# A change to a kernel

A Trainium2 kernel in raw Bass. Each change is traced through the code before it is run; then its result is given, and at the end why.

## The inputs

The reference program's inputs, by name, type and shape:

~~~text
L0_attn_x: float32 [8, 512, 256]
L0_attn_w_gate: float32 [256, 4]
L0_attn_w_q: float32 [256, 128]
L0_attn_w_k: float32 [4, 256, 128]
L0_attn_w_v: float32 [4, 256, 256]
L0_attn_w_gk1: float32 [4, 256, 16]
L0_attn_w_gk2: float32 [4, 16, 128]
L0_attn_b_gk: float32 [4, 128]
L0_attn_w_ks: float32 [256, 128]
L0_attn_w_vs: float32 [256, 256]
L0_attn_w_gk1s: float32 [256, 16]
L0_attn_w_gk2s: float32 [16, 128]
L0_attn_b_gks: float32 [128]
L0_attn_w_g: float32 [256, 256]
L0_attn_w_o: float32 [256, 256]
L0_attn_norm_w: float32 [64]
L0_ffn_Ws: float32 [256, 8]
L0_ffn_bs: float32 [8]
L0_ffn_W1: float32 [8, 256, 1024]
L0_ffn_b1: float32 [8, 1024]
L0_ffn_W2: float32 [8, 1024, 256]
L0_ffn_b2: float32 [8, 256]
~~~

## The kernel

This version passes the check below. Parts that the changes do not touch are left out, as marked.

~~~python
from contextlib import ExitStack
from itertools import product
import concourse.bass as bass
from concourse import mybir
F32 = mybir.dt.float32
BF16 = mybir.dt.bfloat16
F16 = mybir.dt.float16
I32 = mybir.dt.int32
ALU = mybir.AluOpType
ACT = mybir.ActivationFunctionType
AX = mybir.AxisListType
P = 128
B, S, D = 8, 512, 256
NT = B * S // P
TB = S // P
NH, HDK, HDV = 4, 32, 64
M, CAP = 4, 256
# ... lines 18 to 20 left out
CH = 64
NCH = S // CH
NSH = B
NG = NSH + B * M * CAP // S
# ... lines 25 to 48 left out
def half(c, h):
    at = c if h < 2 else 1 - c
    return slice(CH * at, CH * at + CH)
def routed(g):
    return FIRST <= g < NG - 1
def step_of(s, first):
    b, odd = divmod(s - first, 2)
    return b if not odd and 0 <= b < B else None
def build(nc, x, w_gate, w_q, w_k, w_v, w_gk1, w_gk2, b_gk, w_ks, w_vs, w_gk1s, w_gk2s, b_gks, w_g, w_o,
# ... lines 58 to 64 left out
    with ExitStack() as ctx:
# ... lines 66 to 71 left out
        attn = ctx.enter_context(nc.psum_tensor("attn", [P, 4, 512], F32))
        flat = [ctx.enter_context(nc.psum_tensor(f"bank{i}", [P, 512], F32)) for i in range(4, 8)]
        bank = [attn[:, i, :] for i in range(4)] + [t[:, :] for t in flat]
# ... lines 75 to 77 left out
        after = sb("after", [P, P])
# ... lines 79 to 145 left out
        eq = dv("eq", [P, S])
        ek = dv("ek", [P, S])
        fe = dv("fe", [P, 2, NCH])
        qd = dv("qd", [P, S])
        kd = dv("kd", [P, S])
        kt = dv("kt", [P, TB, P])
        vv = dv("vv", [P, 2, TB, D])
        am = dv("am", [P, NH, TB, CH])
        vst = dv("vst", [P, NCH, HDV])
        tst = dv("tst", [P, NCH, HDV])
# ... lines 156 to 234 left out
        d_z = sem("d_z"); d_k = sem("d_k"); d_q = sem("d_q"); d_v = sem("d_v")
        d_y = sem("d_y"); d_soft = sem("d_soft"); d_g = sem("d_g")
        d_scan = sem("d_scan"); d_lo = sem("d_lo"); d_dec = sem("d_dec")
        d_f = sem("d_f"); d_ek = sem("d_ek"); d_eq = sem("d_eq"); d_kd = sem("d_kd"); d_qd = sem("d_qd")
        d_kp = sem("d_kp"); d_kt = sem("d_kt"); d_s = sem("d_s"); d_am = sem("d_am"); d_vs = sem("d_vs")
        d_u = sem("d_u"); d_chain = sem("d_chain"); d_t = sem("d_t"); d_o = sem("d_o"); d_ob = sem("d_ob")
# ... lines 241 to 245 left out
        f_on = sem("f_on"); f_on2 = sem("f_on2"); f_tp = sem("f_tp"); f_ont = sem("f_ont")
        f_y = sem("f_y"); f_x1 = sem("f_x1"); out_st = sems("out_st", 2)
        f_st = sem("f_st"); f_mv = sem("f_mv"); f_lnv = sem("f_lnv"); f_rstd = sem("f_rstd")
        f_shift = sem("f_shift"); f_xn2 = sem("f_xn2"); xp_st = sem("xp_st"); f_tp2 = sem("f_tp2"); f_xt2 = sem("f_xt2")
        f_l = sem("f_l"); f_l8 = sem("f_l8")
# ... lines 251 to 266 left out
        def _(pool):
# ... lines 268 to 272 left out
            def select(ap, pattern, base, mult, op=ALU.is_ge, fill=0.0):
                step(nc.gpsimd.affine_select(out=ap, in_=ap, compare_op=op, fill=fill, base=base,
                                             pattern=pattern, channel_multiplier=mult))
# ... lines 276 to 294 left out
            for c in range(2):
                select(causal[CH * c:CH * c + CH, :], [[1, CH]], 0, -1)
            rstd_a(3)
            step(nc.gpsimd.memset(rmask[:, :], 1.0))
            step(nc.gpsimd.memset(rmask[:, :].rearrange("p (c t) -> p c t", c=NCH)[:, :, CH // 2:CH // 2 + 1], 0.0))
            for h in range(2):
                step(nc.gpsimd.iota(ibuf[:, (B // 2) * h:(B // 2) * h + (B // 2), :, :],
                                    pattern=[[0, (B // 2)], [0, TB], [CAP, M]],
                                    base=CAP - 1, channel_multiplier=0))
# ... lines 304 to 312 left out
            for m in range(M):
                step(nc.gpsimd.memset(keyw[:, m:m + 1], float(M - m)))
            step(nc.gpsimd.memset(am[:, :, :, :], 0.0))
# ... lines 316 to 321 left out
            moves = list(product(range(TB), range(2)))
            def scatter(b, lo, hi):
                for j, k in moves[lo:hi]:
                    t = b * TB + j
                    nc.gpsimd.indirect_dma_start(
                        x_c[b], bass.IndirectOffsetOnAxis(sidx[:, k, t:t + 1], 0), xn[:, t, :], None,
                        bounds_check=MROWS - 1, oob_is_err=False).then_inc(scat[b % 2], 16)
            def gather_back(b, lo, hi):
                for j, k in moves[lo:hi]:
                    t = b * TB + j
                    nc.gpsimd.indirect_dma_start(
                        og[:, b % 2, k, j, :], None, o_m[b],
                        bass.IndirectOffsetOnAxis(gidx[:, k, t:t + 1], 0),
                        bounds_check=MROWS - 1, oob_is_err=False).then_inc(f_g[b % 2], 16)
            pool.wait_ge(r_idx, 4)
            pool.wait_ge(zero_st, 16 * B)
            def scatter_slot(b, s):
                if b >= 2:
                    pool.wait_ge(scat[b % 2], 16 * 2 * TB * (b // 2))
                pool.wait_ge(d_u, s)
                scatter(b, 0, 3)
                pool.wait_ge(d_o, s)
                scatter(b, 3, 6)
                pool.wait_ge(d_q, s + 1)
                scatter(b, 6, 8)
            def gather_slot(b, s):
                last = FIRST + 2 * b + 1
                pool.wait_ge(d_st[last % 2], 16 * (last // 2 + 1))
                pool.wait_ge(d_st[(last - 1) % 2], 16 * ((last - 1) // 2 + 1))
                if b >= 2:
                    pool.wait_ge(f_oa, b - 1)
                if b < LAST:
                    pool.wait_ge(d_u, s)
                    gather_back(b, 0, 3)
                    pool.wait_ge(d_o, s)
                    gather_back(b, 3, 6)
                    pool.wait_ge(d_q, s + 1)
                    gather_back(b, 6, 8)
                else:
                    pool.wait_ge(d_q, NG)
                    gather_back(b, 0, 2)
                    pool.wait_ge(d_u, NG)
                    gather_back(b, 2, 8)
            for b in range(LAST):
                scatter_slot(b, b + 3)
            pool.wait_ge(scat[0], 16 * 2 * TB * (B // 2))
# ... lines 368 to 388 left out
            for e in range(E):
# ... lines 390 to 393 left out
                for j in range(JT):
                    pool.wait_ge(e_ye, JT * e + j + 1)
                    nc.gpsimd.indirect_dma_start(
                        outf, bass.IndirectOffsetOnAxis(idxs[:, e, j:j + 1], 0), ye[:, e % 2, j, :], None,
                        bounds_check=B * S - 1, oob_is_err=True, compute_op=ALU.add).then_inc(e_st, 16)
            pool.wait_ge(e_st, 16 * JT * E)
        @block.sync
        def _(sp):
# ... lines 402 to 417 left out
            def clear_rooms(lo, hi):
                for b in range(lo, hi):
# ... lines 420 to 433 left out
            for h in range(2):
                sp.dma_start(nwc[HDV * h:HDV * h + HDV, :], norm_w.rearrange("(n a) -> n a", a=1)).then_inc(w_in2, 16)
# ... lines 436 to 450 left out
            def store_group(g):
                if g == NG - 1:
                    return
                sp.wait_ge(d_ob, g + 1)
                n = g - FIRST
                rows = o_m[n // 2][S * (n % 2):S * (n % 2) + S, :] if routed(g) else o_s[S * g:S * g + S, :]
# ... lines 457 to 474 left out
            def store_out(b):
                sp.wait_ge(f_x1, 2 * b + 2)
# ... lines 477 to 509 left out
            sp.wait_ge(d_v, 2 * NG)
# ... lines 511 to 523 left out
        def _(act):
# ... lines 525 to 570 left out
            def values(g, h):
                act.wait_ge(d_v, 2 * g + h + 1)
                if g >= 2:
                    act.wait_ge(d_o, g - 1)
                nc.scalar.activation(vv[:, g % 2, 2 * h:2 * h + 2, :],
                                     bank[7].rearrange("p (j d) -> p j d", j=2), ACT.Copy).then_inc(d_vs, 1)
# ... lines 577 to 585 left out
            def group_out(g):
                act.wait_ge(d_o, g + 1)
                if g >= 2:
                    act.wait_ge(d_st[g % 2], 16 * (g // 2))
                rows = ob[:, g % 2, :, :].rearrange("p j (h v) -> p h j v", h=NH)
                heads = attn[:, :, 0:TB * HDV].rearrange("p h (j v) -> p h j v", j=TB)
                nc.scalar.activation(rows[:, 0:2, :, :], heads[:, 0:2, :, :], ACT.Copy)
                for c in range(2):
                    ins = nc.scalar.activation(rows[CH * c:CH * c + CH, 2:4, :, :],
                                               heads[half(c, 2), 2:4, :, :], ACT.Copy)
                ins.then_inc(d_ob, 1)
            def keys_in(g):
                act.wait_ge(d_kp, g + 1)
                if g >= 1:
                    act.wait_ge(d_u, g)
                nc.scalar.activation(kt[:, :, :].rearrange("p j c -> p (j c)"), bank[5], ACT.Copy).then_inc(d_kt, 1)
            def decays(g):
                lo, hi = slice(0, CH // 2), slice(CH // 2, CH)
                chunks = lambda a: a.rearrange("p (c t) -> p c t", c=NCH)
                act.wait_ge(d_dec, g + 1)
                if g >= 2:
                    act.wait_ge(d_t, g - 1)
                nc.scalar.activation(fe[:, g % 2, 0:NCH - 1].unsqueeze(2),
                                     chunks(cum[:, :])[:, 1:NCH, CH // 2 - 1:CH // 2], ACT.Exp, scale=1.0 / GN)\
                    .then_inc(d_f, 1)
                if g >= 1:
                    act.wait_ge(d_kd, g)
                nc.scalar.activation(ek[:, :], dec[:, :], ACT.Exp, scale=-1.0 / GN).then_inc(d_ek, 1)
                if g >= 1:
                    act.wait_ge(d_qd, g)
                for half_, at in ((lo, dec), (hi, cum)):
                    ins = nc.scalar.activation(chunks(eq[:, :])[:, :, half_], chunks(at[:, :])[:, :, half_], ACT.Exp,
                                               scale=1.0 / GN)
                ins.then_inc(d_eq, 1)
            def squares(b):
                act.wait_ge(f_oa, b + 1)
                nc.scalar.activation(osq, oa, ACT.Square).then_inc(f_sq, 1)
            def head_rstd(b):
                act.wait_ge(f_hs, b + 1)
                nc.scalar.activation(hl[:, :], hs[:, :], ACT.Ln, bias=epst[:, 0:1], scale=1.0 / HDV)\
# ... lines 626 to 641 left out
            def out_t(b, at=(0, 1)):
                for k in range(2):
                    act.wait_ge(f_tp, 2 * b + k + 1)
                    nc.scalar.activation(ont[:, k, :], bank[at[k]], ACT.Copy).then_inc(f_ont, 1)
            def norm_t(b):
                for k in range(2):
                    act.wait_ge(f_tp2, 2 * b + k + 1)
                    nc.scalar.activation(xn2t[:, k, :], bank[2 + k], ACT.Copy).then_inc(f_xt2, 1)
# ... lines 650 to 655 left out
            def group_out_last():
                rows = ob[:, (NG - 1) % 2, :, :].rearrange("p j (h v) -> p h j v", h=NH)
                heads = attn[:, :, 0:TB * HDV].rearrange("p h (j v) -> p h j v", j=TB)
                act.wait_ge(d_o, NG)
                act.wait_ge(d_st[(NG - 1) % 2], 16 * ((NG - 1) // 2))
                for q in range(2):
                    j = slice(2 * q, 2 * q + 2)
                    nc.scalar.activation(rows[:, 0:2, j, :], heads[:, 0:2, j, :], ACT.Copy)
                    for c in range(2):
                        ins = nc.scalar.activation(rows[CH * c:CH * c + CH, 2:4, j, :],
                                                   heads[half(c, 2), 2:4, j, :], ACT.Copy)
                    ins.then_inc(d_ob, 1)
# ... lines 668 to 670 left out
            def head_rstd_half(h):
                at = slice(2 * NH * h, 2 * NH * h + 2 * NH)
                act.wait_ge(f_hs, LAST + h + 1)
                nc.scalar.activation(hl[:, at], hs[:, at], ACT.Ln, bias=epst[:, 0:1], scale=1.0 / HDV)\
                    .then_inc(f_hl, 1)
                act.wait_ge(f_hl, LAST + h + 1)
                nc.scalar.activation(hr[:, at], hl[:, at], ACT.Exp, scale=-0.5).then_inc(f_hr, 1)
            def row_rstd_half(h):
                at = slice(2 * h, 2 * h + 2)
                act.wait_ge(f_mv, LAST * TB + 2 * h + 2)
                nc.scalar.activation(lnv[:, at], mv[:, at, 1], ACT.Ln, bias=epst[:, 0:1]).then_inc(f_lnv, 1)
                act.wait_ge(f_lnv, LAST + h + 1)
                nc.scalar.activation(rstd[:, at], lnv[:, at], ACT.Exp, scale=-0.5).then_inc(f_rstd, 1)
# ... lines 684 to 687 left out
                                         bias=shift[:, j:j + 1], scale=rstd[:, j:j + 1]).then_inc(f_xn2, 1)
            def out_t_half(h):
                act.wait_ge(f_tp, 2 * LAST + h + 1)
                nc.scalar.activation(half_cols(ont, h), by_k(bank[h]), ACT.Copy).then_inc(f_ont, 1)
            def norm_t_half(h):
                act.wait_ge(f_tp2, 2 * LAST + h + 1)
                nc.scalar.activation(half_cols(xn2t_of[LAST], h), by_k(bank[2 + h]), ACT.Copy).then_inc(f_xt2, 1)
            softplus(0)
            decays(0)
            for s in range(NG):
                head, turn, route, stats = (step_of(s, f) for f in (11, 12, 15, 14))
                values(s, 0)
                if s + 1 < NG:
                    softplus(s + 1)
                if 1 <= s <= NG:
                    group_out(s - 1)
                if route is not None:
                    norm2(route)
                if head is not None:
                    squares(head)
                if turn is not None:
                    out_t(turn)
                if route is not None:
                    norm_t(route)
                if s < NG:
                    keys_in(s)
                    values(s, 1)
                if routed(s + 2):
                    rows_in(s + 2, 0)
                if s + 1 < NG:
                    decays(s + 1)
                if routed(s + 2):
                    rows_in(s + 2, 1)
                if head is not None:
                    head_rstd(head)
                if stats is not None:
                    row_rstd(stats)
            group_out_last()
            out_t(LAST - 1, (4, 7))
            row_rstd(LAST - 2)
            norm2(LAST - 2)
# ... lines 729 to 748 left out
            def rows_t(e, r):
                for k in range(2):
                    act.wait_ge(e_tp, 2 * e + k + 1)
                    nc.scalar.activation(xet[:, r, k, :], bank[k][:, :], ACT.Copy).then_inc(e_xt, 1)
            def e_slot(e, r, first, last, col):
                if not first:
                    act.wait_ge(e_y, JT * (e - 1))
                for f in range(FT):
# ... lines 757 to 759 left out
                    if f == 3 and not last:
                        rows_t(e + 1, 1 - r)
            rows_t(0, 0)
            for e in range(E):
                e_slot(e, e % 2, e < 2, e == E - 1, lambda f: slice(e * FT + f, e * FT + f + 1))
        @block.vector
        def _(dve):
            def stats_a(b):
# ... lines 768 to 775 left out
                nc.vector.tensor_scalar(vare[:, b % 2, :], mva[:, b % 2, :, 1], EPS, None, ALU.add).then_inc(a_var, 1)
            def norm_a(b):
                dve.wait_ge(a_rstd, b + 1)
                for j in range(TB):
                    nc.vector.tensor_scalar(xn[:, b * TB + j, :], xa[:, b % 4, j, :], mva[:, b % 2, j, 0:1],
                                            rstda[:, b % 2, j:j + 1], ALU.subtract, ALU.mult).then_inc(a_xn, 1)
# ... lines 782 to 806 left out
            def probabilities():
                dve.wait_ge(r_exp, 1)
                step(nc.vector.tensor_reduce(rs[1][:, :], rt[1][:, :, :], AX.X, ALU.add))
                step(nc.vector.reciprocal(rs[2][:, :], rs[1][:, :]))
                step(nc.vector.tensor_tensor(rt[2][:, :, :], rt[1][:, :, :], per_m(rs[2][:, :]), ALU.mult))
            def top(k):
# ... lines 813 to 816 left out
                step(nc.vector.tensor_tensor(rt[6][:, :, :], rt[3][:, :, :], keyb, ALU.mult))
                step(nc.vector.tensor_reduce(rs[5][:, :], rt[6][:, :, :], AX.X, ALU.max))
                step(nc.vector.tensor_tensor(pick[k][:, :, :], rt[6][:, :, :], per_m(rs[5][:, :]), ALU.is_equal))
                if k == 0:
                    step(nc.vector.scalar_tensor_tensor(rt[7][:, :, :], pick[0][:, :, :], -4.0, prob[:, :, :],
                                                        ALU.mult, ALU.add))
                else:
                    nc.vector.tensor_tensor(rt[8][:, :, :], pick[0][:, :, :], pick[1][:, :, :], ALU.add)\
                        .then_inc(r_rout, 1)
                    step(nc.vector.tensor_tensor(rs[6][:, :], value[0][:, :], value[1][:, :], ALU.add))
                    step(nc.vector.reciprocal(rs[7][:, :], rs[6][:, :]))
            def room():
                dve.wait_ge(r_suf, 1)
                suf = bank[4][:, 0:NT * M].rearrange("p (t m) -> p t m", m=M)
                step(nc.vector.tensor_scalar(rt[0][:, :, :], suf, float(CAP - 1), None, ALU.is_le))
# ... lines 832 to 834 left out
            def assign(k):
                step(nc.vector.tensor_tensor(rt[2][:, :, :], pick[k][:, :, :], rt[0][:, :, :], ALU.mult))
                step(nc.vector.tensor_reduce(rs[8][:, :], rt[2][:, :, :], AX.X, ALU.add))
                step(nc.vector.tensor_tensor(rt[3][:, :, :], rt[2][:, :, :], rt[1][:, :, :], ALU.mult))
                step(nc.vector.tensor_reduce(rs[9][:, :], rt[3][:, :, :], AX.X, ALU.add))
                step(nc.vector.tensor_tensor(rs[10][:, :], value[k][:, :], rs[7][:, :], ALU.mult))
                step(nc.vector.tensor_tensor(wt[:, k, :], rs[10][:, :], rs[8][:, :], ALU.mult))
                nc.vector.tensor_copy(gidx[:, k, :], rs[9][:, :]).then_inc(r_idx, 1)
                step(nc.vector.tensor_scalar(rs[10][:, :], rs[8][:, :], -OUT_OF_RANGE, OUT_OF_RANGE,
                                             ALU.mult, ALU.add))
                step(nc.vector.tensor_tensor(rs[11][:, :], rs[10][:, :], rs[9][:, :], ALU.add))
# ... lines 846 to 853 left out
            def gate_in(g):
                dve.wait_ge(d_z, g + 1)
                z = bank[4]
                if not routed(g):
                    ins = nc.vector.tensor_scalar(ybuf[:, :], z, bcol[:, SHARED:SHARED + 1], None, ALU.add)
                else:
                    m = pieces(g)[0][0]
                    ins = nc.vector.tensor_tensor(ybuf[:, :].rearrange("p (m t) -> p m t", m=2),
                                                  z.rearrange("p (m t) -> p m t", m=2),
                                                  bcol[:, m:m + 2].unsqueeze(2).to_broadcast([P, 2, CAP]), ALU.add)
                ins.then_inc(d_y, 1)
            def masked(g):
                dve.wait_ge(d_s, g + 1)
                if g >= 1:
                    dve.wait_ge(d_o, g)
                nc.vector.copy_predicated(
                    am[:, :, :, :],
                    causal[:, :].bitcast(I32).unsqueeze(1).unsqueeze(1).to_broadcast([P, NH, TB, CH]),
                    attn[:, :, 0:TB * CH].rearrange("p h (j t) -> p h j t", j=TB)).then_inc(d_am, 1)
            def gate_log(g):
                dve.wait_ge(d_soft, 3 * g + 3)
                nc.vector.scalar_tensor_tensor(ybuf[:, :], ybuf[:, :], 0.0, zln[:, :], ALU.min, ALU.subtract)\
                    .then_inc(d_g, 1)
            def states(g):
                dve.wait_ge(d_u, g + 1)
                dve.wait_ge(d_f, g + 1)
                heads = [lo // CH for _, lo, _ in pieces(g)]
                for c in range(NCH - 1):
                    u = bank[5 + c % 2][:, CH * (c // 2):CH * (c // 2) + CH]
# ... lines 883 to 886 left out
                    else:
                        chained(nc.vector.scalar_tensor_tensor(vst[:, c, :], vst[:, c - 1, :],
                                                               fe[:, g % 2, c - 1:c], u, ALU.mult, ALU.add))
                if g >= 1:
                    dve.wait_ge(d_o, g)
                nc.vector.tensor_tensor(tst[:, 1:NCH, :], vst[:, 0:NCH - 1, :],
                                        fe[:, g % 2, 0:NCH - 1].unsqueeze(2).to_broadcast([P, NCH - 1, HDV]),
                                        ALU.mult).then_inc(d_t, 1)
            def scan(g):
# ... lines 896 to 899 left out
                nc.vector.tensor_tensor_scan(cum[:, :], rmask[:, :], ybuf[:, :], 0.0, ALU.mult, ALU.add)\
                    .then_inc(d_scan, 1)
            def distances(g):
                lo, hi = slice(0, CH // 2), slice(CH // 2, CH)
# ... lines 904 to 906 left out
                mid = cum_c[:, :, CH // 2 - 1:CH // 2]
                nc.vector.tensor_tensor(dec_c[:, :, lo], cum_c[:, :, lo], mid.to_broadcast([P, NCH, CH // 2]),
                                        ALU.subtract).then_inc(d_lo, 1)
                nc.vector.tensor_scalar(dec_c[:, :, hi], cum_c[:, :, hi], -GATED, None, ALU.max)
                dve.wait_ge(d_lo, g + 1)
                nc.vector.tensor_scalar(dec_c[:, :, lo], dec_c[:, :, lo], GATED, None, ALU.min).then_inc(d_dec, 1)
            def decayed_keys(g):
                dve.wait_ge(d_ek, g + 1)
                dve.wait_ge(d_k, g + 1)
                if g >= 1:
                    dve.wait_ge(d_s, g)
                nc.vector.tensor_tensor(kd[:, :], bank[5], ek[:, :], ALU.mult).then_inc(d_kd, 1)
            def decayed_queries(g):
                dve.wait_ge(d_eq, g + 1)
                dve.wait_ge(d_q, g + 1)
                if g >= 1:
                    dve.wait_ge(d_o, g)
                nc.vector.scalar_tensor_tensor(qd[:, :], bank[6], float(HDK) ** -0.5, eq[:, :],
                                               ALU.mult, ALU.mult).then_inc(d_qd, 1)
            def head_weights():
                dve.wait_ge(w_in2, 16 * W_IN2)
                nc.vector.tensor_scalar(wo[:, :, :], wo[:, :, :], nwc[:, 0:1], None, ALU.mult).then_inc(wo_n, 1)
            def combine(b):
                dve.wait_ge(f_sh[b % 2], 16 * (b // 2 + 1))
                sh = osh[b % 2]
                dve.wait_ge(f_g[b % 2], 16 * 2 * TB * (b // 2 + 1))
                if b:
                    dve.wait_ge(f_tp, 2 * b)
                for j in range(TB):
                    t = b * TB + j
                    nc.vector.scalar_tensor_tensor(oa[:, j, :], og[:, b % 2, 0, j, :], wt[:, 0, t:t + 1],
                                                   sh[:, j, :], ALU.mult, ALU.add).then_inc(f_a0, 1)
                for j in range(TB):
                    t = b * TB + j
                    dve.wait_ge(f_a0, t + 1)
                    ins = nc.vector.scalar_tensor_tensor(oa[:, j, :], og[:, b % 2, 1, j, :], wt[:, 1, t:t + 1],
                                                         oa[:, j, :], ALU.mult, ALU.add)
                ins.then_inc(f_oa, 1)
            def head_squares(b):
                dve.wait_ge(f_sq, b + 1)
                nc.vector.tensor_reduce(hs[:, :], osq.rearrange("p j (h v) -> p (j h) v", h=NH),
                                        AX.X, ALU.add).then_inc(f_hs, 1)
            def gated(b):
                dve.wait_ge(f_hr, b + 1)
                nc.vector.tensor_tensor(on.rearrange("p j (h v) -> p (j h) v", h=NH),
                                        oa.rearrange("p j (h v) -> p (j h) v", h=NH),
                                        hr[:, :].unsqueeze(2).to_broadcast([P, TB * NH, HDV]), ALU.mult)\
                    .then_inc(f_on, 1)
                dve.wait_ge(f_on, b + 1)
                nc.vector.tensor_tensor(on2, on, gs[:, b * TB:b * TB + TB, :], ALU.mult).then_inc(f_on2, 1)
            def residual(b):
                dve.wait_ge(x_re[b % 2], 16 * (b // 2 + 1))
                for q in range(2):
                    dve.wait_ge(f_y, 2 * b + q + 1)
                    at = x1[:, b % 2, 2 * q:2 * q + 2, :]
                    nc.vector.tensor_tensor(at, bank[q if b < LAST - 1 else 5 + q].rearrange("p (j d) -> p j d", j=2), at, ALU.add)\
                        .then_inc(f_x1, 1)
            def row_stats(b):
                dve.wait_ge(f_x1, 2 * b + 2)
# ... lines 966 to 972 left out
            def norm_shift(b):
                dve.wait_ge(f_rstd, b + 1)
                nc.vector.scalar_tensor_tensor(shift[:, :], mv[:, :, 0], -1.0, rstd[:, :], ALU.mult, ALU.mult)\
                    .then_inc(f_shift, 1)
            def router(b):
                dve.wait_ge(f_l, b + 1)
                nc.vector.tensor_tensor(l8[:, b * TB:b * TB + TB, :],
                                        bank[2 if b < LAST - 3 else 4][:, 0:TB * E].rearrange("p (j e) -> p j e", e=E),
                                        bsb[:, :].unsqueeze(1).to_broadcast([P, TB, E]), ALU.add).then_inc(f_l8, 1)
            def combine_half(h):
                dve.wait_ge(d_ob, NG + h)
# ... lines 984 to 986 left out
                for j in (2 * h, 2 * h + 1):
                    t = LAST * TB + j
                    nc.vector.scalar_tensor_tensor(oa[:, j, :], og[:, LAST % 2, 0, j, :], wt[:, 0, t:t + 1],
                                                   ob[:, (NG - 1) % 2, j, :], ALU.mult, ALU.add).then_inc(f_a0, 1)
                for j in (2 * h, 2 * h + 1):
                    t = LAST * TB + j
                    dve.wait_ge(f_a0, t + 1)
                    ins = nc.vector.scalar_tensor_tensor(oa[:, j, :], og[:, LAST % 2, 1, j, :], wt[:, 1, t:t + 1],
                                                         oa[:, j, :], ALU.mult, ALU.add)
                ins.then_inc(f_oa, 1)
            def head_squares_half(h):
                dve.wait_ge(f_sq, LAST + h + 1)
                nc.vector.tensor_reduce(hs[:, 2 * NH * h:2 * NH * h + 2 * NH],
                                        osq[:, 2 * h:2 * h + 2, :].rearrange("p j (h v) -> p (j h) v", h=NH),
                                        AX.X, ALU.add).then_inc(f_hs, 1)
            def gated_half(h):
                at = slice(2 * h, 2 * h + 2)
                dve.wait_ge(f_hr, LAST + h + 1)
                nc.vector.tensor_tensor(on[:, at, :].rearrange("p j (h v) -> p (j h) v", h=NH),
                                        oa[:, at, :].rearrange("p j (h v) -> p (j h) v", h=NH),
                                        hr[:, 2 * NH * h:2 * NH * h + 2 * NH].unsqueeze(2)
                                        .to_broadcast([P, 2 * NH, HDV]), ALU.mult).then_inc(f_on, 1)
                dve.wait_ge(f_on, LAST + h + 1)
                t = LAST * TB + 2 * h
                nc.vector.tensor_tensor(on2[:, at, :], on[:, at, :], gs[:, t:t + 2, :], ALU.mult).then_inc(f_on2, 1)
            def residual_half(h):
# ... lines 1013 to 1015 left out
                at = x1[:, LAST % 2, 2 * h:2 * h + 2, :]
                nc.vector.tensor_tensor(at, bank[5 + h].rearrange("p (j d) -> p j d", j=2), at, ALU.add)\
                    .then_inc(f_x1, 1)
            def row_stats_half(h):
                dve.wait_ge(f_x1, 2 * LAST + h + 1)
# ... lines 1021 to 1026 left out
            def norm_shift_half(h):
                at = slice(2 * h, 2 * h + 2)
# ... lines 1029 to 1031 left out
            def router_half(h):
                dve.wait_ge(f_l, LAST + h + 1)
                t = LAST * TB + 2 * h
                nc.vector.tensor_tensor(l8[:, t:t + 2, :],
                                        bank[4 if h == 0 else 7][:, 0:2 * E].rearrange("p (j e) -> p j e", e=E),
                                        bsb[:, :].unsqueeze(1).to_broadcast([P, 2, E]), ALU.add).then_inc(f_l8, 1)
# ... lines 1038 to 1043 left out
            for s in range(NG):
                head, turn, out_, stats, shift_, logit = (step_of(s, f) for f in (11, 12, 13, 14, 15, 16))
# ... lines 1046 to 1123 left out
            dve.wait_ge(f_l8, B + 1)
# ... lines 1125 to 1142 left out
            def search(n, r):
# ... lines 1144 to 1160 left out
                nc.vector.scalar_tensor_tensor(add4[:, :], digit4[:, :], 1.0, steps[:, r, 0:1],
                                               ALU.mult, ALU.mult).then_inc(s_add, 1)
# ... lines 1163 to 1186 left out
            nc.vector.tensor_tensor(place[:, 0, :], place[:, 0, :], place[:, 2, :], ALU.add).then_inc(s_place, 1)
# ... lines 1188 to 1206 left out
            def token_list(q):
                dve.wait_ge(s_sel, q + 1)
                nc.vector.tensor_scalar(idxs[:, EG * q:EG * q + EG, :], attn[:, 0:EG, 8 * q:8 * q + JT], float(B * S // 2),
                                        None, ALU.add).then_inc(s_list, 1)
# ... lines 1211 to 1233 left out
            for e in range(E):
# ... lines 1235 to 1239 left out
                for j in range(JT):
# ... lines 1241 to 1249 left out
                    nc.vector.tensor_scalar(ye[:, r, j, :], yb[:, j, :], gcol[:, e, j:j + 1], None,
                                            ALU.mult).then_inc(e_ye, 1)
        @block.tensor
        def _(pe):
# ... lines 1254 to 1306 left out
            def mm(out_, l, r, a=True, z=True):
                return nc.tensor.matmul(out_, l, r, start=a, stop=z, skip_group_check=True)
            def columns(g, k, lo, hi):
                return xt[:, (g - FIRST) % 2, k, lo:hi] if routed(g) else xT[:, shared_batch(g), k, lo:hi]
            def channels(dst, w, g):
                for m, lo, hi in pieces(g):
                    for k in range(2):
                        ins = mm(dst[:, lo:hi], w(m)[:, k, :], columns(g, k, lo, hi), k == 0, k == 1)
                return ins
            def gate(g):
                if routed(g):
# ... lines 1318 to 1323 left out
            def keys(g):
                if g >= 1:
                    pe.wait_ge(d_t, g)
                channels(bank[5], lambda m: wk[:, m, :, :], g).then_inc(d_k, 1)
            def queries(g):
                if g >= 1:
                    pe.wait_ge(d_t, g)
                channels(bank[6], lambda m: wq[:, :, :], g).then_inc(d_q, 1)
            def values(g, h):
                if g or h:
                    pe.wait_ge(d_vs, 2 * g + h)
                for j in (2 * h, 2 * h + 1):
                    m = [p[0] for p in pieces(g) if p[1] <= P * j < p[2]][0]
                    for k in range(2):
                        ins = mm(bank[7][:, D * (j % 2):D * (j % 2) + D], columns(g, k, P * j, P * j + P),
                                 wv[:, m, k, :], k == 0, k == 1)
                ins.then_inc(d_v, 1)
            def rows_t(g, k):
                n = g - FIRST
                if k == 0:
                    pe.wait_ge(d_in[n % 2], 16 * (n // 2 + 1))
                    pe.wait_ge(d_y, g)
                else:
                    pe.wait_ge(d_xt, 2 * n + 1)
                for j in range(TB):
                    ins = nc.tensor.transpose(bank[4][:, P * j:P * j + P], xin[:, n % 2, j, P * k:P * k + P],
                                              ident[:, :])
                ins.then_inc(d_xp, 1)
            def keys_t(g):
                pe.wait_ge(d_kd, g + 1)
                for j in range(TB):
                    ins = nc.tensor.transpose(bank[5][:, P * j:P * j + P], kd[:, P * j:P * j + P], ident[:, :])
                ins.then_inc(d_kp, 1)
            def scores(g):
                pe.wait_ge(d_qd, g + 1)
                if g >= 1:
                    pe.wait_ge(d_ob, g)
                turn, out_, route, logit = (step_of(g, f) for f in (12, 13, 15, 16))
                if turn is not None:
                    pe.wait_ge(f_ont, 2 * turn + 2)
                if out_ is not None:
                    pe.wait_ge(f_x1, 2 * out_ + 2)
                if route is not None:
# ... lines 1367 to 1379 stand in the diff
                pe.wait_ge(d_qd, g + 1)
                pe.wait_ge(d_vs, 2 * g + 2)
                ends = [hi // CH - 1 for _, _, hi in pieces(g)]
                for j in range(TB):
                    for h in range(NH):
                        for c in range(2):
                            if 2 * j + c in ends:
                                continue
                            s = slice(CH * c, CH * c + CH)
                            r = slice(HDK * h, HDK * h + HDK)
                            ins = mm(bank[5 + c][r, CH * j:CH * j + CH], kt[s, j, r],
# ... lines 1391 to 1400 stand in the diff
                        if n in heads:
                            continue
# ... lines 1403 to 1417 stand in the diff
                pe.wait_ge(d_y, 3)
                cnt = bank[4][:, 0:NT * M]
                rflat = rt[8][:, :, :].rearrange("p t m -> p (t m)")
                nc.tensor.matmul(cnt, after[:, :], rflat, start=True, stop=False, skip_group_check=True)
                r4 = rflat.rearrange("p (b j m) -> p b j m", b=B, m=M)
                c4 = cnt.rearrange("p (b j m) -> p b j m", b=B, m=M)
                for d in range(1, TB):
                    ins = nc.tensor.matmul(c4[:, :, 0:TB - d, :], ones[:, :], r4[:, :, d:TB, :], start=False,
                                           stop=(d == TB - 1), skip_group_check=True)
                ins.then_inc(r_suf, 1)
            def turned(b, at=(0, 1)):
                pe.wait_ge(f_on2, b + 1)
                if b:
                    pe.wait_ge(f_x1, 2 * b)
                for k in range(2):
                    for j in range(TB):
                        ins = nc.tensor.transpose(bank[at[k]][:, P * j:P * j + P], on2[:, j, P * k:P * k + P],
                                                  ident[:, :])
                    ins.then_inc(f_tp, 1)
            def project(b, at=0):
# ... lines 1438 to 1440 left out
                pe.wait_ge(f_ont, 2 * b + 2)
                for j in range(TB):
                    for k in range(2):
                        ins = mm(bank[at + j // 2][:, D * (j % 2):D * (j % 2) + D], ont[:, k, P * j:P * j + P],
# ... lines 1445 to 1447 left out
            def norm_t(b):
                pe.wait_ge(f_xn2, b * TB + TB)
                if 1 <= b < LAST - 2:
                    pe.wait_ge(f_l8, b)
                if b >= 1:
                    pe.wait_ge(f_xt2, 2 * b)
# ... lines 1454 to 1458 left out
            def route(b, at=2):
                pe.wait_ge(f_xt2, 2 * b + 2)
                if b:
                    pe.wait_ge(f_l8, b)
                for j in range(TB):
                    for k in range(2):
                        ins = mm(bank[at][:, E * j:E * j + E], xn2t[:, k, P * j:P * j + P], wsb[:, k, :],
                                 k == 0, k == 1)
                ins.then_inc(f_l, 1)
            def turned_half(h):
                pe.wait_ge(f_on2, LAST + h + 1)
                pe.wait_ge(f_ont, 2 * LAST)
# ... lines 1471 to 1475 left out
            def project_half(h):
                pe.wait_ge(f_ont, 2 * LAST + h + 1)
                pe.wait_ge(f_x1, 2 * LAST)
                for j in range(2):
                    for k in range(2):
                        ins = mm(bank[5 + h][:, D * j:D * j + D], ont[:, k, P * (2 * h + j):P * (2 * h + j) + P],
                                 wo[:, k, :], k == 0, k == 1)
                ins.then_inc(f_y, 1)
            def norm_t_half(h):
                pe.wait_ge(f_xn2, LAST * TB + 2 * h + 2)
                pe.wait_ge(f_xt2, 2 * LAST)
# ... lines 1487 to 1491 left out
            def route_half(h):
                pe.wait_ge(f_xt2, 2 * LAST + h + 1)
                pe.wait_ge(f_l8, LAST)
                for j in range(2):
                    for k in range(2):
                        ins = mm(bank[4 if h == 0 else 7][:, E * j:E * j + E],
                                 xn2t_of[LAST][:, k, P * (2 * h + j):P * (2 * h + j) + P], wsb[:, k, :],
# ... lines 1499 to 1513 stand in the diff
                    turned(step_of(s, 12))
                if step_of(s, 13) is not None:
                    project(step_of(s, 13))
                if step_of(s, 15) is not None:
# ... lines 1518 to 1534 stand in the diff
            route(LAST - 3, 4)
            pe.wait_ge(d_ob, NG + 1)
            norm_t(LAST - 2)
            turned_half(0)
            turned_half(1)
            route(LAST - 2, 4)
# ... lines 1541 to 1543 left out
            route(LAST - 1, 4)
# ... lines 1545 to 1548 left out
            pe.wait_ge(f_l8, B + 1)
# ... lines 1550 to 1554 left out
            with pe.Fori(0, 15) as i:
                pe.wait_ge(s_cmp, i + 1)
                mm(bank[1][:, 0:3], same_b[:, :], reached[:, 0:3]).then_inc(s_cnt, 1)
            pe.wait_ge(s_incl, 2)
            pe.wait_ge(c_step, CONST_STEPS + 2)
            mm(bank[1][:, 4:6], below[:, :], incl[:, :, NT * E - 1:NT * E].rearrange("p k a -> p (k a)"), True, False)
            mm(bank[1][:, 5:6], same[:, :], incl[:, 0, NT * E - 1:NT * E], False, True).then_inc(s_offs, 1)
# ... lines 1562 to 1565 left out
            for q in range(2):
                e = slice(EG * q, EG * q + EG)
                pe.wait_ge(s_oh, q + 1)
                for t in range(NT):
                    ins = mm(bank[3 + q][:, 0:EG * LO], oha[:, e, :, t].rearrange("p e c -> p (e c)"),
# ... lines 1571 to 1573 left out
                for r in range(4):
                    for i in range(EG):
                        at = slice(32 * i, 32 * i + 32)
                        ins = mm(bank[i][32 * r:32 * r + 32, 8 * q:8 * q + JT], ident[at, at],
                                 cidx[at, q, :].rearrange("p (e j r) -> p e r j", e=EG, r=4)[:, i, r, :])
# ... lines 1579 to 1581 left out
            def rows_t(e):
                pe.wait_ge(e_x[e % 3], 16 * JT * (e // 3 + 1))
                if e >= 1:
                    pe.wait_ge(e_xt, 2 * e)
                if e >= 2:
                    pe.wait_ge(e_h, FT * (e - 1))
                for k in range(2):
                    for j in range(JT):
                        ins = nc.tensor.transpose(bank[k][:, P * j:P * j + P], xe[:, e % 3, j, P * k:P * k + P],
                                                  ident[:, :])
                    ins.then_inc(e_tp, 1)
            def hidden(e, r):
                pe.wait_ge(e_w[e % NW], 32 * (e // NW + 1))
                pe.wait_ge(e_xt, 2 * e + 2)
                for f in range(FT):
                    if e or f >= 4:
                        pe.wait_ge(e_gl, FT * e + f - 3)
                    for k in range(2):
                        ins = mm(bank[2 + f % 4][:, :], w1s[e % NW][:, k, P * f:P * f + P], xet[:, r, k, :],
                                 k == 0, k == 1)
                    ins.then_inc(e_h, 1)
                    if f == 3 and e + 1 < E:
                        rows_t(e + 1)
            def output(e, r):
                pe.wait_ge(e_gl, FT * e + FT)
                for j in range(JT):
# ... lines 1608 to 1610 left out
                    for f in range(FT):
                        ins = mm(bank[6 + j % 2][:, 0:D], ht[:, r, f, P * j:P * j + P], w2s[e % NW][:, f, :],
                                 f == 0, f == FT - 1)
                    ins.then_inc(e_y, 1)
            rows_t(0)
# ... lines 1616 to 1648 left out
~~~

## The check

Each version is built for the chip and then run in the instruction-level simulator with its race detector on. The run must end, and the outputs must be finite and agree with the reference within bounds. A version can fail by a data race, a semaphore race, a deadlock, NaN or inf, wrong values, a read of memory that it has not written, or a refusal by the build. The simulator fills memory that was never written with NaN and refuses most reads of bytes that still belong to an earlier tile. The race detector takes semaphore waits and drains, with what follows from them, as order. Queue order serves between TensorE's matmuls and transposes, except in the row-tile case below; on another engine it does not order a compute instruction's write after an earlier compute instruction's read, whatever the distance. It also counts as data races, when nothing orders them, two engines on one PSUM bank and 32-partition quadrant, reads included; two matmuls from different row tiles of one tiling mode into one bank and quadrant; and two Pool instructions in which different Q7 cores both read or both write the same 16 partitions, the cores being counted from each operand's start partition. A wait on an engine's compute instruction covers its earlier compute instructions. Most reads of SBUF or PSUM bytes last written under another tensor's name are refused, padding included.

## Change 1, to the kernel above

~~~diff
--- before.py
+++ after.py
@@ -1367,13 +1367,10 @@
                     pe.wait_ge(f_xt2, 2 * route + 2)
                 if logit is not None:
                     pe.wait_ge(f_l8, logit + 1)
-                for j, h, c, lo in product(range(TB), range(NH), range(2), range(2)):
-                    lo = lo * CH // 2
-                    s = slice(P * j + CH * c + lo, P * j + CH * c + lo + CH // 2)
-                    t = slice(P * j + CH * c + lo, P * j + CH * c + CH)
-                    to = slice(CH * c + lo, CH * c + lo + CH // 2)
+                for j, c, h in product(range(TB), range(2), range(NH)):
+                    t = slice(P * j + CH * c, P * j + CH * c + CH)
                     r = slice(HDK * h, HDK * h + HDK)
-                    ins = mm(bank[h][to, CH * j + lo:CH * j + CH], kd[r, s], qd[r, t])
+                    ins = mm(bank[h][CH * c:CH * c + CH, CH * j:CH * j + CH], kd[r, t], qd[r, t])
                 ins.then_inc(d_s, 1)
             def updates(g):
                 pe.wait_ge(d_kt, g + 1)
@@ -1391,10 +1388,15 @@
                                      vv[s, g % 2, j, HDV * h:HDV * h + HDV])
                 ins.then_inc(d_u, 1)
             def outputs(g):
+                pe.wait_ge(d_am, g + 1)
+                for j in range(TB):
+                    for i in range(2):
+                        for c, h in ((0, i), (1, 3 - i), (1, 1 - i), (0, 2 + i)):
+                            s = slice(CH * c, CH * c + CH)
+                            mm(bank[h][half(c, h), HDV * j:HDV * j + HDV], am[s, h, j, :],
+                               vv[s, g % 2, j, HDV * h:HDV * h + HDV], j == 0, False)
                 pe.wait_ge(d_t, g + 1)
-                pe.wait_ge(d_am, g + 1)
                 heads = [lo // CH for _, lo, _ in pieces(g)]
-                opened = set()
                 for j in range(TB):
                     for c in range(2):
                         n = 2 * j + c
@@ -1403,15 +1405,7 @@
                         t = slice(CH * n, CH * n + CH)
                         for h in range(NH):
                             r = slice(HDK * h, HDK * h + HDK)
-                            mm(bank[h][half(c, h), HDV * j:HDV * j + HDV], qd[r, t], tst[r, n, :],
-                               (c, h) not in opened, False)
-                            opened.add((c, h))
-                for j in range(TB):
-                    for i in range(2):
-                        for c, h in ((0, i), (1, 3 - i), (1, 1 - i), (0, 2 + i)):
-                            s = slice(CH * c, CH * c + CH)
-                            ins = mm(bank[h][half(c, h), HDV * j:HDV * j + HDV], am[s, h, j, :],
-                                     vv[s, g % 2, j, HDV * h:HDV * h + HDV], False, True)
+                            ins = mm(bank[h][half(c, h), HDV * j:HDV * j + HDV], qd[r, t], tst[r, n, :], False, True)
                 ins.then_inc(d_o, 1)
             def counts():
                 pe.wait_ge(r_rout, 1)
@@ -1499,15 +1493,16 @@
                                  k == 0, k == 1)
                 ins.then_inc(f_l, 1)
             gate(0)
+            values(0, 0)
             for s in range(NG):
-                values(s, 0)
+                if s >= 1:
+                    updates(s - 1)
                 if s + 1 < NG:
                     gate(s + 1)
                 if s >= 1:
                     outputs(s - 1)
-                if s < NG:
-                    keys(s)
-                    queries(s)
+                keys(s)
+                queries(s)
                 if s >= 1:
                     pe.wait_ge(d_ob, min(s, NG))
                 if step_of(s, 12) is not None:
@@ -1518,17 +1513,18 @@
                     norm_t(step_of(s, 15))
                 if step_of(s, 16) is not None:
                     route(step_of(s, 16))
-                if s < NG:
-                    keys_t(s)
-                    values(s, 1)
-                    if s == 1:
-                        counts()
-                    if routed(s + 2):
-                        rows_t(s + 2, 0)
-                    scores(s)
-                    if routed(s + 2):
-                        rows_t(s + 2, 1)
-                    updates(s)
+                keys_t(s)
+                values(s, 1)
+                if s == 1:
+                    counts()
+                if routed(s + 2):
+                    rows_t(s + 2, 0)
+                scores(s)
+                if routed(s + 2):
+                    rows_t(s + 2, 1)
+                if s + 1 < NG:
+                    values(s + 1, 0)
+            updates(NG - 1)
             outputs(NG - 1)
             turned(LAST - 1, (4, 7))
             project(LAST - 1, 5)
~~~

### Trace

**Step 1. Hunks in order.**
- Scores: 32-key blocks become full 64x64 blocks, `bank[h][CH*c:CH*c+CH, CH*j:CH*j+CH]` from `kd[r, t]`, `qd[r, t]`; banks 0-3, `d_s`.
- Outputs, first part: the `am`·`vv` products come first, with start `j == 0`, after `d_am`; the wait on `d_t` moves below them; `opened` goes.
- Outputs, second part: `qd`·`tst` comes second, start False, stop True; its last matmul carries `d_o`.
- Loop head: `values(0, 0)` is hoisted; `updates(s - 1)` opens iteration s (banks 5, 6, `d_u`).
- Loop tail: `values(s + 1, 0)` closes iteration s (bank 7, `d_v`); `updates(NG - 1)` follows the loop; the always true `if s < NG` guards go.

**Step 2. Scores: coverage and tiles.** For j=0, c=0, h=0 the write is bank 0, partitions 0-63, columns 0-63. For j=3, c=1, h=3 it is bank 3, partitions 64-127, columns 192-255. Together they cover the 256 columns that `masked` reads. K is 32 at row 32h and M is 64 at column 0 or 64, the same shapes that `qd[r, t]`, `tst[r, n, :]` already use in outputs. Bank h always receives row tile h in this mode, so no two row tiles of the mode meet in one bank and quadrant. `mm` defaults to start True and each block is written once; clearing bits of finished neighbours leaves their data, as the Trainium skill's PSUM page states.

**Step 3. Scores: the newly computed block.** The old code skipped keys 32-63 against queries 0-31. Is that block harmful? `rmask` is zero at column 32 of each chunk, so `cum` restarts there. For the low half `dec` is `cum - mid`, not negative, at most GATED; for the high half it is `cum`, at least -GATED. Thus `ek` is large for high keys and `eq` large for low queries, and their product may reach exp(2·GATED/GN). GATED, GN and the inputs are not printed, so overflow to inf is possible in principle but cannot be shown. Where would it go? `causal` is selected with base 0, multiplier -1 and pattern +1, so query minus key >= 0 is kept and this block is masked. `copy_predicated` into `am`, zeroed once by Pool, writes only where the predicate holds. No multiplication touches the discarded value, so neither inf nor NaN travels into `am`. An inf standing in PSUM remains a small residual doubt about what the check notices.

**Step 4. Outputs: who opens each region?** At j=0, i=0 the tuples are (0,0), (1,3), (1,1), (0,2). `half` gives bank 0 low, bank 3 low (1-c=0), bank 1 high, bank 2 high. At i=1 they are (0,1), (1,2), (1,0), (0,3): bank 1 low, bank 2 low, bank 0 high, bank 3 high. Each of the eight bank halves is opened exactly once. A start clears the bank over two quadrants; the other half has different quadrants. At j=1, 2, 3 start is False on columns 64j onward, whose bits the opener cleared, so these overwrite the old scores. At j=0 the columns are 0-63 and are written by the opener itself. No later start occurs in the group, so nothing is lost.

**Step 5. Outputs: the second product.** It adds at n = 2j+c outside `heads`, onto bits set by the first part: bank h, `half(c, h)`, columns 64j. That is the same address as the am product for (j, c, h), so intra and inter sums meet in the right place. A head chunk (n=0, and a second piece's first chunk) gets only the am part, which is the intended value. Its stop flag stays False. Does that matter? The PSUM page says `last_mm` has no observable effect, and `mm` sets `skip_group_check=True`; in `counts` the last j column also gets only a stop False write before `room` reads it. The order of two fp32 addends changes only rounding.

**Step 6. Row tiles in outputs.** The am products use 64-row tiles at 64c. In bank 0 low only c=0 occurs; in bank 3 low only c=1. Every bank half sees one c. The second part uses 32-row tiles, bank h with row h. The two parts differ in tiling mode, so the rule about row tiles of one mode is not met. PE matmuls complete in program order.

**Step 7. Waits of outputs.** `masked(g)` reads banks 0-3 and increments `d_am`; the first am matmul follows `pe.wait_ge(d_am, g + 1)`, so the bank reads and the `am` write are done. `vv` needs `d_vs` 2g+2, waited in `updates(g)`, which still precedes outputs(g) in every iteration and after the loop. `tst` is read only after `d_t`. While the am part runs, DVE may be in `states`, which reads banks 5 and 6: disjoint from banks 0-3. `masked(g+1)` overwrites `am` after `d_o` g+1, and the `d_o` increment on the last `qd`·`tst` matmul follows all am reads. The last n is 7, not a head, so `ins` is defined.

**Step 8. Reordered updates and values.** The old queue had `updates(s)`, then `values(s+1, 0)`; the new one swaps just that pair. Iteration 0: `values(1, 0)` waits `d_vs` 2, which `updates(0)` also waits. ACT reaches that through `values(0, 1)`, after `keys_in(0)`, which needs `d_kp` 1 and no `d_u`. Middle, s=5: `values(6, 0)` waits `d_vs` 12; ACT needs `d_u` 5 in `keys_in(5)`, given by `updates(4)` at the head of iteration 5. Last: s=NG-1 issues no `values(s+1, 0)`, then `updates(NG - 1)` waits `d_kt` NG and `d_vs` 2NG. There is no cycle among the printed waits. The DVE loop order is left out, but updates gains no dependency that it lacked, since it already waited on the same `d_vs`.

**Step 9. Banks 5, 6, 7.** Bank 7 is rewritten only after ACT's `values(s, 1)` copy. ACT's copy into `vv[:, (s+1) % 2]` waits `d_o` s, so outputs(s-1) has read that slot. Banks 5 and 6: `updates(s-1)` runs after `d_kt` s and `d_qd` s, so ACT and DVE have read them; `keys(s)` and `queries(s)` wait `d_t` s, after `states(s-1)`. `keys_in(s)` waits `d_u` s before it overwrites `kt`. Between scores(s) and outputs(s) only `rows_t` (bank 4), values (bank 7), updates (5, 6) and gate are issued; gate's output is read in bank 4 by `gate_in`, though its waits are left out.

**Step 10. Weighing.** No race, cycle or lost accumulation was found. The riskiest new access is the am product overwriting score columns in banks 0-3 before `d_t`; `pe.wait_ge(d_am, g + 1)` closes it. The remaining risk is overflow in the masked score block, contained by `copy_predicated`. The forecast is that the version passes.

Verdict before the run: it passes the check (chance of passing: 80 in 100).

### Result

The version produced NaN or inf.

~~~text
NonfiniteError: attn has 6 nonfinite elements, 0.00457763671875%
~~~

## Trying a fix

Step 3 found the overflow but trusted the mask to contain it. The total behind 6 and 0.00457763671875% is 131072 = 128·4·256, exactly the `attn[:, :, 0:TB * CH]` operand of `masked`. The check refuses inf at that read, before `copy_predicated` discards it. The repair must not compute late keys against early queries.

~~~diff
--- before.py
+++ after.py
@@ -1368,8 +1368,11 @@
                 if logit is not None:
                     pe.wait_ge(f_l8, logit + 1)
-                for j, c, h in product(range(TB), range(2), range(NH)):
-                    t = slice(P * j + CH * c, P * j + CH * c + CH)
+                for j, h, c, lo in product(range(TB), range(NH), range(2), range(2)):
+                    lo = lo * CH // 2
+                    s = slice(P * j + CH * c + lo, P * j + CH * c + lo + CH // 2)
+                    t = slice(P * j + CH * c + lo, P * j + CH * c + CH)
+                    to = slice(CH * c + lo, CH * c + lo + CH // 2)
                     r = slice(HDK * h, HDK * h + HDK)
-                    ins = mm(bank[h][CH * c:CH * c + CH, CH * j:CH * j + CH], kd[r, t], qd[r, t])
+                    ins = mm(bank[h][to, CH * j + lo:CH * j + CH], kd[r, s], qd[r, t])
                 ins.then_inc(d_s, 1)
             def updates(g):
~~~

Keys 32 to 63 meet only queries 32 to 63, so the overflowing product is never formed. The skipped block keeps older finite contents, as in the passing kernel; its first contents likely come from left-out code. Output ordering, the later `d_t` wait and the moved `updates` and `values` stay. Their openers cover all eight bank halves, and no new wait cycle is visible. A second fault hidden by the early stop, in values or in left-out DVE order, remains possible. Chance of passing: 88 in 100.

The patched version passed the check.

The run confirms that without the product of late keys and early queries the check passes; the patched version was not run on a chip. The patch cures the fault, and adds no wait. It gives up one part of the change, the full 64x64 score blocks, and keeps the reordered outputs, updates and values. The patch restores the old score loop line for line, so its run tested those hunks together without the larger score blocks. That the skipped block's first contents come from left-out code is a guess. The printed code shows no second place to mend.

## Why change 1 failed

The deciding rule is the check's: it lists NaN or inf as a failure, and the message shows that this covers `attn` in PSUM, not only the outputs. A mask applied at the read comes too late for it.

What protected these lines before the change was the split by `lo`: keys from 32 on met only queries from 32 on, so the product bounded by exp(2·GATED/GN) was not formed. GATED and GN are not printed, so the magnitude rests on the message.

A chip would likely not be harmed (not run): by the code, `causal` discards the block, and the `am` products then overwrite the columns on cleared bits, as the PSUM page has it. Here only the checker is seen to object.

The trace in hindsight. Step 3 reached the right block and the right bound, then closed it: "No multiplication touches the discarded value, so neither inf nor NaN travels into `am`." That holds for `am`, but the inf left in PSUM was put down as "a small residual doubt about what the check notices", though the check lists NaN or inf as a failure and `masked` hands the entire score view to `copy_predicated`. Step 10 repeats the error with "contained by `copy_predicated`".

The printed code gave warning. The clamps at GATED and -GATED in `distances` bound each factor, and the pairs that the removed loop kept never multiply two large ones: early key with late query gives factors at most 1, and within a half the two exponents share a reference. Asking why that loop split by `lo` would have shown this.

The openers in step 4 and the `d_vs` values in step 8 recount correctly, and the patched version passes with both in place.

To carry over. When a change merges blocks of a decay-scaled product, bound the exponents of each newly computed block, even a masked one, because this check also fails an inf in an operand that is later discarded.
